# A change to a kernel

A Trainium2 kernel in raw Bass. Each change is traced through the code before it is run; then its result is given, and at the end why.

## The inputs

The reference program's inputs, by name, type and shape:

~~~text
x: float32 [16, 256, 512]
ctx_1024: float32 [16, 256, 256]
fside_BxSx2_0: float32 [16, 256, 2]
g_xattn: float32 [1]
g_ffn: float32 [1]
L0_xattn_Wq: float32 [512, 512]
L0_xattn_Wkv: float32 [256, 1024]
L0_xattn_Wout: float32 [512, 512]
L0_xattn_bout: float32 [512]
L0_ffn_gate_w: float32 [512, 8]
L0_ffn_up_w: float32 [512, 2048]
L0_ffn_down_w: float32 [2048, 512]
L0_ffn_expert_weight: float32 [512, 512]
L0_ffn_ln_gamma: float32 [512]
L0_ffn_ln_beta: float32 [512]
~~~

## The kernel

This version passes the check below. Parts that the changes do not touch are left out, as marked.

~~~python
from contextlib import ExitStack
import numpy as np
import concourse.bass as bass
from concourse import mybir
from concourse.alu_op_type import AluOpType as ALU
F32 = mybir.dt.float32
F32R = mybir.dt.float32r
ACT = mybir.ActivationFunctionType
AX = mybir.AxisListType
P = 128
B, S, D = 16, 256, 512
CD = 256
NH, HD = 32, 16
# ... lines 14 to 30 left out
INC = 16
Q_PARTS = (0, 1, 0)
K_PARTS = (0, 0, 1)
ROWS_A = 3 * HD
ROWS_B = ROWS_A + 2
STACK_DMAS = len(Q_PARTS) * 2
HALF_ROWS = P // 2
PAIR = P // (4 * HD)
PASSES = ((0, 0), (1, 0), (0, 1))
DELAY = 3
SCHEDULE = {
# ... lines 42 to 44 left out
    3: ("m1", "Q0"),
# ... lines 46 to 58 left out
BANK = {
    "X0": "P", "Q0": "P", "X1": "P", "Q1": "P", "qT0": "P", "qT1": "P", "V0": "P",
    "K0": "M", "m1": "M", "V1": "T", "kT0": "M", "K1": "M", "kT1": "M", "m0": "M",
    "b0": "T", "b1": "T", "O0": "T", "O1": "T",
}
LAG = {
    "X0": 2, "Q0": 2, "X1": 2, "Q1": 2, "qT0": 2, "qT1": 2, "K0": 2, "kT0": 2, "K1": 2, "kT1": 2,
    "m0": 1, "V1": 1, "V0": 1, "m1": 0,
# ... lines 67 to 82 left out
CUT = [x[:-1] for names in SCHEDULE.values() for x in names if x[-1] == "<"]
TWO_STEP = ("X0", "X1", "qT0", "qT1", "kT0", "kT1", "m0", "m1")
ROPES = ("K0", "Q0", "K1", "Q1")
R_AT = HALF_ROWS
R_ROWS = 2 * NH // 2
# ... lines 88 to 90 left out
def live(name, i):
    return not isinstance(i, int) or (2 if LAG[name] == 2 else 0) <= i + LAG[name] < B
def names_at(i, s):
    return FIRST.get(s, ()) if isinstance(i, int) and i == -1 else SCHEDULE[s]
def opened(name, b):
    return isinstance(b, int) and (name, b) in OPENING
def first_maxima(b, u):
    return isinstance(b, int) and b == 0 and u < STEPS - DELAY
def before(names, i):
    if isinstance(i, int):
# ... lines 101 to 108 left out
def last_logits(b, s):
    return isinstance(b, int) and b == B - 1 and s >= DELAY
def some(count):
    return not isinstance(count, int) or count > 0
def within(b):
    return not isinstance(b, int) or 0 <= b < B
def flamingo_gated(nc, x, ctxT, posT, g_x, g_f, wq, wkv, wout, bout, gate, up, down, wexp, gamma, beta, out):
# ... lines 116 to 119 left out
    with ExitStack() as stack:
# ... lines 121 to 156 left out
        st_q, st_k = [None, None], [None, None]
        st_q[0] = sb1("stq0", [P, STEPS, S], F32R)
# ... lines 159 to 171 left out
        st_q[1] = sb1("stq1", [P, STEPS, S], F32R)
# ... lines 173 to 184 left out
        den = under("den", [HALF_ROWS, S // 4])
        den_lo = sb1("den_lo", [HALF_ROWS, S // 4], F32R)
        den_hi = sb1("den_hi", [HALF_ROWS, S // 4], F32R)
# ... lines 188 to 193 left out
        mT = [t[0:NH // 2, :] for t in low]
# ... lines 195 to 201 left out
        ones = st_q[1][:, 0, :].bitcast(F32)
# ... lines 203 to 287 left out
        m_in = sem("m_in")
# ... lines 289 to 347 left out
        def stack_in(x, half, b):
            if opened(x + "T1", b) and b == 1:
                return second_in[x][half], STACK_DMAS * INC
            return st_in[x][half], STACK_DMAS * INC * (1 if isinstance(b, int) and b == 0 else b)
# ... lines 352 to 368 left out
        tile_at = {(B - 1, 5): 0, (B - 1, 8): 1, (B - 1, 11): 2, (B - 1, 14): 3}
        norm_at = {(i, s - 2): u for (i, s), u in tile_at.items()}
        split_at = {(B - 1, 6): 0, (B - 1, 9): 1, (B - 1, 12): 2, (B - 1, 15): 3}
        ahead_w = 6
        def planned(plan, i, s):
            return plan.get((i, s)) if isinstance(i, int) else None
        def w_at(m):
            return ffn_chunks[ahead_w + 3 * m:ahead_w + 3 * (m + 1)]
        def ffn_chunk(key):
            kind, m = key
            if kind == "up":
                return up_d[:, :, m * P:(m + 1) * P], [w[:, :, m * P:(m + 1) * P] for w in up_s]
            if kind == "dn":
                return down[m * P:(m + 1) * P, :], [w[:, m, :] for w in dn_s]
            return wexp[m * P:(m + 1) * P, :], [w[:, m, :] for w in ex_s]
        def raw2(k, key):
            r = y_s[:, k % 4, :]
            return r.rearrange("p (c n) -> p c n", c=KC) if key[0] == "up" else r
        def alone(eng):
            eng.sem_inc(passed, 1)
        block = stack.enter_context(nc.Block())
        def phase1(eng, iteration, ahead=0):
            for i in range(-1, 2):
                iteration(i, i)
            for i in range(2, B - 2 - 2 * ahead):
                iteration(i, i % 2)
            for i in range(B - 2 - 2 * ahead, B):
                iteration(i, i)
        @block.sync
        def _(sp):
            def load_x(b, t):
                n = b * TT + t
                if some(n - 1):
                    sp.wait_ge(xn_made, n - 1)
                alone(sp)
                sp.dma_start(xin[t][:], xt_d[n]).then_inc(x_in[t], INC)
            def load_ctx(b):
                if some(b):
                    sp.wait_ge(ctx_split, 2 * b)
                alone(sp)
                sp.dma_start(ctx_raw[:], ctx_d[b]).then_inc(ctx_in, INC)
            def load_stack(b, par, half, x):
                if some((b - 2) * STEPS + 8 * (half + 1)):
                    sp.wait_ge(b_done, (b - 2) * STEPS + 8 * (half + 1))
                    alone(sp)
                slots = slice(8 * half, 8 * half + 8)
                dst, parts, src = ((st_q[par], Q_PARTS) if x == "q" else (st_k[par], K_PARTS)) + (turned_tiles(x, b),)
                sp.wait_ge(*taken_of(x + "T1", b))
                alone(sp)
                for r, part in enumerate(parts):
                    for q in range(2):
                        row, low = 64 * q + r, HALF_ROWS * half + PAIR * HD * q
                        sp.dma_start(dst[row:row + ROWS_A - r:len(parts), slots, :].rearrange("d (l c) s -> d l (c s)", c=KC).bitcast(F32),
                                     src[part][low:low + PAIR * HD, :, :].rearrange("p c s -> p (c s)").bitcast(F32)
                                     ).then_inc(stack_in(x, half, b)[0], INC)
            def gather_den(b, h):
                sp.wait_ge(av_taken, GROUPS * b + GROUPS // 2 * (h + 1))
                if some(2 * b + h):
                    sp.wait_ge(rc_in, 2 * INC * (2 * b + h))
                    alone(sp)
                sp.dma_start(den[:, :], av_s[HD:P:32, GROUPS // 2 * h:GROUPS // 2 * (h + 1), :]
                             .rearrange("j g (r s) -> j (g r) s", r=4)).then_inc(den_in, INC)
            def scatter_recips(b, h):
                n = 2 * b + h
                sp.wait_ge(rc_made, 3 * (n + 1))
                if some(n):
                    freed, of = ("b0", b) if h else ("b1", b - 1)
                    sp.wait_ge(done[BANK[freed]], number(freed, of))
                alone(sp)
                for k, part in enumerate((den_hi, den_lo)):
                    sp.dma_start(recips[NH // 2 * k:NH // 2 * (k + 1), :].bitcast(F32), part[:, :].bitcast(F32)).then_inc(rc_in, INC)
            def move_av(b, h):
                sp.wait_ge(av_taken, GROUPS * b + GROUPS // 2 * (h + 1))
                last = b - 1 if h else b - 2
                if last >= 0:
                    sp.wait_ge(done[BANK["O1"]], number("O1", last))
                alone(sp)
                for j in range(MOVES):
                    sp.dma_start(numer(b, h)[j:P:4, :, :].rearrange("p c s -> p (c s)"),
                                 av_s[32 * j:32 * j + HD, GROUPS // 2 * h:GROUPS // 2 * (h + 1), :]
# ... lines 449 to 454 stand in the diff
                        sp.dma_start(st_q[par][row:row + 1, 8 * half:8 * half + 8, :].bitcast(F32),
                                     mT[part][q:NH // 2:2, :].bitcast(F32)).then_inc(m_in, INC)
            def load_residual(bt):
                for t in range(TT):
                    n = bt * TT + t
                    if some(bt):
                        sp.wait_ge(x1_out[t], INC * bt)
                    if isinstance(bt, int) and bt == 0:
                        sp.wait_ge(spread_made, 4)
                    alone(sp)
                    sp.dma_start(xres[t][:], xt_d[n]).then_inc(res_in[t], INC)
            def store_x1(b, t):
                sp.wait_ge(taken[BANK[f"O{t}"]], number(f"O{t}", b))
                alone(sp)
                sp.dma_start(x1_d[b * TT + t], xres[t][:]).then_inc(x1_out[t], INC)
            def iteration(i, par):
                if isinstance(i, int) and i < 0:
                    return
                b2, b1, bt = i + 2, i + 1, i - 1
                ending = isinstance(i, int) and i == B - 1
                late = isinstance(i, int) and i >= B - 2
                if ending:
                    first_tiles()
                if late:
                    gather_den(bt, 1)
                if within(b1) and not opened("kT1", b1):
                    load_stack(b1, (par + 1) % 2, 1, "k")
                if within(bt) and not late:
# ... lines 483 to 497 stand in the diff
                        scatter_recips(bt, 1)
                if within(b1) and not opened("kT1", b1):
                    load_stack(b1, (par + 1) % 2, 1, "q")
                if within(i + 3):
                    load_x(i + 3, 0)
                    load_x(i + 3, 1)
                    load_ctx(i + 3)
                if ending:
                    first_rest()
                gather_den(i, 0)
                move_av(i, 0)
                if ending:
                    for key in ffn_chunks[4:6]:
                        load_w(key)
                if within(b2):
                    load_stack(b2, par % 2, 0, "k")
                if within(bt):
                    store_x1(bt, 0)
                if within(b1):
                    load_max(b1, (par + 1) % 2, 0)
                if within(b2):
                    load_stack(b2, par % 2, 0, "q")
                scatter_recips(i, 0)
                if ending:
                    load_w(ffn_chunks[6])
            def load_raw(start, end):
                for k in range(start, end):
                    sp.dma_start(raw1[k], chunks[k][0]).then_inc(w_raw[k], INC)
            def load_w(key):
                k = chunk_no[key]
                if k >= W1 + 4:
                    sp.wait_ge(f_lo, k - W1 - 3)
                sp.dma_start(raw2(k, key), ffn_chunk(key)[0]).then_inc(f_raw[k % 4], INC)
            def first_tiles():
                sp.wait_ge(b_done, STEPS * (B - 1))
                sp.wait_ge(roped, len(ROPES) * B)
                sp.wait_ge(taken[BANK["qT1"]], number("qT1", B - 1))
                for x in "qk":
                    for half in range(2):
                        sp.wait_ge(*stack_in(x, half, B - 1))
                sp.wait_ge(taken[BANK["V0"]], number("V0", B - 1))
                for t in range(TT):
                    sp.wait_ge(x1_out[t], INC * (BLK // S))
                for u in range(UT):
                    sp.dma_start(first_fx[u][:], x1_d[u]).then_inc(first_in[u], INC)
            def first_rest():
                sp.dma_start(g_gamma[:], gamma.partition_broadcast(P)).then_inc(f_small, INC)
                sp.dma_start(g_beta[:], beta.partition_broadcast(P)).then_inc(f_small, INC)
                sp.dma_start(gt_raw[:], gate.rearrange("(c p) e -> p c e", p=P)).then_inc(f_small, INC)
            load_x(0, 0)
            sp.dma_start(pos_s, posT).then_inc(pos_in, INC)
            load_raw(0, CC)
            load_ctx(0)
            load_x(0, 1)
            load_raw(CC, EARLY)
            sp.wait_ge(ones_made, 1)
            for i in range(2):
                for q in range(2):
                    row = 64 * q + ROWS_A
                    sp.dma_start(st_k[i][row:row + 2, :, :].bitcast(F32),
                                 ones[row:row + 2, :].unsqueeze(1).to_broadcast([2, STEPS, S])).then_inc(k_ones, INC)
            load_x(1, 0)
            load_ctx(1)
            sp.dma_start(g_att[:], g_x.partition_broadcast(P)).then_inc(small_in, INC)
            sp.dma_start(g_ffn[:], g_f.partition_broadcast(P)).then_inc(small_in, INC)
            sp.dma_start(gbout[:], bout.partition_broadcast(P)).then_inc(small_in, INC)
            load_raw(EARLY, W1)
            load_x(1, 1)
            sp.wait_ge(k_ones, 4 * INC)
            for half in range(2):
                for x in "kq":
                    load_stack(0, 0, half, x)
            load_x(2, 0)
            load_x(2, 1)
            load_ctx(2)
            for x in "kq":
                load_stack(1, 1, 0, x)
            load_max(0, 0, 0)
            for x in "kq":
                load_stack(1, 1, 1, x)
            phase1(sp, iteration, ahead=1)
# ... lines 579 to 582 left out
            move_av(B - 1, 1)
            scatter_recips(B - 1, 1)
# ... lines 585 to 588 left out
            def fblock(j, first_block=False, last=False):
# ... lines 590 to 607 left out
                elif not last:
# ... lines 609 to 619 left out
        def _(pool):
# ... lines 621 to 629 left out
            def make_spread():
# ... lines 631 to 639 left out
                rows = slice(R_AT, R_AT + R_ROWS)
                nc.gpsimd.tensor_copy(low[1][rows, :], xres[1][rows, 0:S]).then_inc(spread_made, 1)
# ... lines 642 to 668 left out
            def iteration(i, par):
                b2, bt = i + 2, i - 1
                prepares = within(b2) and not opened("K0", b2)
# ... lines 672 to 674 left out
                if isinstance(i, int) and i == B - 1:
                    inv_std(NT + 1)
                if within(bt):
                    rest_av(bt, 0)
                if prepares:
                    rope_sum(b2, "Q0")
                ending = isinstance(i, int) and i == B - 1
                if ending:
                    inv_std(NT + 2)
                if within(bt):
                    if isinstance(i, int) and bt == 0:
                        pool.wait_ge(bias_made, 1)
                    for t in range(TT):
                        pool.wait_ge(res_in[t], INC * (bt + 1))
# ... lines 689 to 691 left out
                if within(bt):
                    rest_av(bt, 1)
                if prepares:
                    rope_sum(b2, "Q1")
                if within(i + 3):
                    inv_std((i + 3) * TT + 1)
                    split_ctx(i + 3, (par + 1) % 2)
                if ending:
# ... lines 700 to 724 left out
            phase1(pool, iteration, ahead=1)
# ... lines 726 to 751 left out
        def _(act):
# ... lines 753 to 760 left out
            def job(name, i, par):
                if not live(name, i) or (name not in TWO_STEP and name[0] != "V"):
                    return
                b, par, bank = i + LAG[name], (par + LAG[name]) % 2, BANK[name]
                psum = {"P": pP, "M": pM, "T": pT}[bank]
                evacuate(name, b, par, psum[:, :], taken[bank] if name[0] == "V" else hi_made[bank])
            def evacuate(name, b, par, psum, made):
# ... lines 768 to 776 left out
                elif name[0] == "m":
                    if some(2 * b + t):
                        act.wait_ge(m_in, 4 * INC * (2 * b + t))
                    nc.scalar.copy(mT[0][:], psum[0:NH // 2, 0:S]).then_inc(made, 1)
                elif name[0] == "X":
                    nc.scalar.copy(xnT[0][:], turned_psum).then_inc(made, 1)
                else:
                    if some(b) and t == 0 and not opened(name, b):
                        for half in range(2):
                            act.wait_ge(*stack_in(name[0], half, b - 1))
# ... lines 787 to 808 left out
            def turned(j, par, u):
                act.wait_ge(x_done, (UT + 2) * j + u + 1)
                src = pX0 if isinstance(j, int) and j == 0 else pX
                nc.scalar.copy(fT[par][0][:, :, u * P:(u + 1) * P],
                               src.rearrange("p (c s) -> p c s", c=KC)).then_inc(x_hi, 1)
            def iteration(i, par):
                for s in range(STEPS):
                    last = isinstance(i, int) and i == B - 1
                    for name in names_at(i, s - 1) if s else names_at(i - 1, STEPS - 1):
                        if name[-1] != "<" and not (last and s == 4 and name == "m1"):
                            job(name, i if s else i - 1, par if s else par + 1)
                    if last and s == 3:
                        job("m1", i, par)
                    if within(i):
                        if isinstance(i, int) and i == 0 and s == 0:
                            act.wait_ge(w_lo, W1 - CC - 2)
                        if isinstance(i, int) and i == 0 and s in (1, 2):
                            for half in range(2):
                                act.wait_ge(*stack_in("kq"[s - 1], half, 1))
# ... lines 828 to 833 left out
                    if s in VALUES and within(i):
                        take_av(i, VALUES[s])
                    elif s == 0 and within(i - 1):
                        take_av(i - 1, GROUPS - 1)
                    if s in ROUNDED and within(i - 1):
# ... lines 839 to 843 left out
                if isinstance(i, int) and i == B - 1:
# ... lines 845 to 852 left out
            for n, (name, b) in enumerate(OPENING):
# ... lines 854 to 865 left out
                for value in OPENING_VALUES.get((name, b), ()):
                    job(value, -1, -1)
            later_setup()
            phase1(act, iteration)
            def fblock(j, par, first_block=False, last=False):
                for m in range(MC):
# ... lines 872 to 879 left out
                    elif some(UT * j):
# ... lines 881 to 897 left out
            def expert_out(j, par, u):
                act.wait_ge(e_done, UT * j + u + 1)
                act.wait_ge(route_made, j + 1)
                if isinstance(j, int) and j == 0:
# ... lines 902 to 912 left out
        def _(pe):
# ... lines 914 to 916 left out
            def product(dst, lhs, rhs, chunks_, half=None):
                low = chunks_ // 2 if half == 1 else 0
                high = chunks_ // 2 if half == 0 else chunks_
# ... lines 920 to 928 left out
            def job(name, i, par):
                name, half = (name[:-1], 0) if name[-1] == "<" else (name, 1 if name in CUT else None)
                if not live(name, i):
                    return
                b, par, bank = i + LAG[name], (par + LAG[name]) % 2, BANK[name]
                psum = {"P": pP, "M": pM, "T": pT}[bank]
                if half != 1:
                    if isinstance(b, int) and b == 0 and name in split_before:
                        pe.wait_ge(w_lo, split_before[name])
                    if some(number(name, b) - 1):
                        pe.wait_ge(taken[bank], number(name, b) - 1)
                last = compute(name, b, par, psum[:, :], half)
                if half != 0:
                    last.then_inc(done[bank], 1)
            def keep_awake(count):
                for _ in range(count):
                    nc.tensor.transpose(opening_banks[-1][:, 0:P], ident[:], ident[:])
            def opening():
                banks = len(opening_banks)
                for n, (name, b) in enumerate(OPENING):
                    keep_awake(AWAKE.get((name, b), 0))
                    if (name, b) == ("K0", 0):
                        pe.wait_ge(wk_lo, CC)
                    if (name, b) == ("Q0", 0):
                        pe.wait_ge(wk_lo, CC + 2)
                        pe.wait_ge(w_lo, split_before["Q0"])
                    if n >= banks:
                        pe.wait_ge(o_taken, n - banks + 1)
                    if name[0] == "Q":
                        pe.wait_ge(*taken_of("X" + name[-1], b))
                    compute(name, b, b, opening_banks[n % banks]).then_inc(o_done, 1)
                    for value in OPENING_VALUES.get((name, b), ()):
                        pe.wait_ge(o_taken, n - 1)
                        job(value, -1, -1)
                pe.wait_ge(o_taken, len(OPENING))
            def compute(name, b, par, psum, half=None):
                t = int(name[-1])
                if name[0] == "X":
                    pe.wait_ge(xn_made, TT * b + t + 1)
                    last = turn(psum, lambda c: xn[:, c * P:(c + 1) * P])
                elif name[0] == "Q":
                    last = product(psum, lambda a, c: xnT[a][:, c, :], lambda w, c: wq_s[w][:, c, :], KC, half)
                elif name[0] == "K":
                    pe.wait_ge(ctx_split, 2 * b + 2)
                    last = product(psum, lambda a, c: ctx_s[par][a][:, c, t * P:(t + 1) * P],
                                   lambda w, c: wk_s[w][:, c, :], CC, half)
                elif name[0] == "V":
                    last = product(psum, lambda a, c: ctx_s[par][a][:, c, t * P:(t + 1) * P],
                                   lambda w, c: wv_s[w][:, c, :], CC, half)
                elif name[0] == "O":
                    pe.wait_ge(at_lo, 2 * b + (1 if half == 0 else 2))
                    cut = slice(t * P, (t + 1) * P)
                    last = product(psum, lambda a, c: rest(b, c // 2)[:, c % 2, cut] if a else aT_hi[:, c, cut], lambda w, c: wo_s[w][:, c, :], KC, half)
                elif name[0] in "qk":
                    rope = name[0].upper() + name[-1]
                    pe.wait_ge(roped, len(ROPES) * b + ROPES.index(rope) + 1)
                    last = turn(psum, lambda c: rot_of(rope, b)[:, c * P:(c + 1) * P])
                elif name[0] == "m":
                    pe.wait_ge(max_done, STEPS * b + 8 * (t + 1))
                    for u in range(TT):
                        last = nc.tensor.transpose(psum[0:NH // 2, u * P:(u + 1) * P],
                                                   mneg[par][:, u, t * 16:(t + 1) * 16], ident[:])
                else:
                    if isinstance(b, int) and b == 0:
                        pe.wait_ge(spread_made, 4)
                    pe.wait_ge(rc_in, 2 * INC * (2 * b + t + 1))
                    alone(pe)
                    for c in range(2):
                        last = nc.tensor.matmul(psum[:, c * S:(c + 1) * S], spread[:, c, :], recips,
                                                start=True, stop=True)
                return last
            def logits_a(b, par, s):
                if s % 8 == 0:
                    for x in "kq":
                        pe.wait_ge(*stack_in(x, s // 8, b))
                        alone(pe)
                two = first_maxima(b, s)
                if some(STEPS * b + s - (1 if two else 0)):
                    pe.wait_ge(max_done, STEPS * b + s - (1 if two else 0))
                psum = pB if two and s % 2 else pA
                for t in range(TT):
                    for q in range(2):
                        rows = slice(64 * q, 64 * q + ROWS_A)
                        last = nc.tensor.matmul(psum[:, q, t * S:(t + 1) * S], st_q[par][rows, s, t * P:(t + 1) * P],
                                                st_k[par][rows, s, :], start=True, stop=True)
# ... lines 1014 to 1020 stand in the diff
                elif some(STEPS * b + s):
                    pe.wait_ge(exp_done, STEPS * b + s - (1 if two else 0))
                psum = pA if two and s % 2 else pB
                for t in range(TT):
                    for q in range(2):
                        rows = slice(64 * q, 64 * q + ROWS_B)
                        last = nc.tensor.matmul(psum[:, q, t * S:(t + 1) * S], st_k[par][rows, s, t * P:(t + 1) * P],
                                                st_q[par][rows, s, :], start=True, stop=True)
                last.then_inc(b_done, 1)
            def times_v(b, par, g):
                pe.wait_ge(exp_done, STEPS * b + 2 * g + 2)
                if g == 0:
                    pe.wait_ge(taken[BANK["V0"]], number("V0", b))
                if some(GROUPS * b + g):
                    pe.wait_ge(av_taken, GROUPS * b + g)
                for t in range(TT):
                    for j in range(4):
                        last = nc.tensor.matmul(pO[32 * j:32 * j + HD + 1, 0:S], v_s[par][:, t, 4 * g + j, :],
                                                probs[:, (2 * g + j // 2) % 4, j % 2, t, :],
                                                start=(t == 0), stop=(t == TT - 1))
                last.then_inc(av_done, 1)
            def turned(j, u):
                n = UT * j + u
                pe.wait_ge(fxn_made, n + 1)
                start = isinstance(j, int) and j == 0
                if start and u == 0:
                    pe.wait_ge(p_taken, total("P"))
                if some((UT + 2) * j + u):
                    pe.wait_ge(x_taken, (UT + 2) * j + u)
                tile = first_fx[u] if start else fx
                turn(pX0 if start else pX, lambda c: tile[:, c * P:(c + 1) * P]).then_inc(x_done, 1)
            def iteration(i, par):
                for s in range(STEPS):
                    if s >= DELAY and within(i + 1):
                        logits_a(i + 1, (par + 1) % 2, s - DELAY)
                    elif s < DELAY and within(i):
                        logits_a(i, par % 2, STEPS - DELAY + s)
                    ahead = ("m1",) if isinstance(i, int) and i == B - 1 and s == 3 else ()
                    for name in ahead:
                        job(name, i, par)
                    if within(i):
                        logits_b(i, par % 2, s)
                    if s in VALUES and within(i):
                        times_v(i, par % 2, VALUES[s])
                    elif s == 0 and within(i - 1):
                        times_v(i - 1, (par + 1) % 2, GROUPS - 1)
                    for name in names_at(i, s):
                        if name not in ahead:
                            job(name, i, par)
                    if planned(tile_at, i, s) is not None:
                        turned(0, planned(tile_at, i, s))
            opening()
            phase1(pe, iteration)
            def routing(j, par):
                pe.wait_ge(x_taken, (UT + 2) * j + UT)
                for c in range(KC):
                    for w in range(2):
                        last = nc.tensor.matmul(pX[0:2 * NEXP, :], gt_s[:, c, :], fT[par][w][:, c, :],
                                                start=(c == 0 and w == 0), stop=(c == KC - 1 and w == 1))
                last.then_inc(x_done, 1)
            def routing_turned(j):
                pe.wait_ge(x_taken, (UT + 2) * j + UT + 1)
                alone(pe)
                for u in range(UT):
                    last = nc.tensor.transpose(pX[:, 2 * u * NEXP:2 * (u + 1) * NEXP], gl[:, u * P:(u + 1) * P],
                                               ident[0:2 * NEXP, 0:2 * NEXP])
                last.then_inc(x_done, 1)
            def hidden(j, par, m, first_block):
                a = MC * j + m
                if some(a - 1):
                    pe.wait_ge(relu_made, a - 1)
                if m == 0:
                    pe.wait_ge(x_taken, (UT + 2) * j + UT)
                if first_block:
                    pe.wait_ge(f_lo, chunk_no["up", m] - W1 + 1)
                product(pU[m % 2], lambda x_, c: up_s[x_][:, c, m * P:(m + 1) * P],
                        lambda w, c: fT[par][w][:, c, :], KC).then_inc(u_done, 1)
            def shared(j, chunks_, first_block, tiles=range(UT)):
                pe.wait_ge(hid_lo, MC * j + chunks_[-1] + 1)
                if chunks_[0] == 0 and some(UT * j):
# ... lines 1101 to 1121 left out
            def fblock(j, par, first_block=False, last=False):
                for m in range(MC):
                    if first_block and m == 0:
                        job("b0", B, B)
# ... lines 1126 to 1134 left out
                    if first_block and m == 3:
                        job("O0<", B, B)
                        job("O0", B, B)
                    if first_block and m == 4:
                        job("O1<", B, B)
                        job("O1", B, B)
                    if 1 <= m < MC - 1:
                        shared(j, (m - 1,), first_block)
                    if first_block and m == 2:
                        job("b1", B, B)
# ... lines 1145 to 1156 left out
        def _(dve):
# ... lines 1158 to 1170 left out
            def turns_and_rest():
# ... lines 1172 to 1178 left out
                for k, part in enumerate((hi_pi, two_pi - hi_pi)):
                    dve.wait_ge(setup, 3 + k)
                    nc.vector.scalar_tensor_tensor(ang, turns, -part, ang, ALU.mult, ALU.add).then_inc(setup, 1)
# ... lines 1182 to 1200 left out
            def job(name, i):
                if not live(name, i) or name[0] == "V":
                    return
                b, bank = i + LAG[name], BANK[name]
                psum = {"P": pP, "M": pM, "T": pT}[bank]
                if name in TWO_STEP:
                    dve.wait_ge(hi_made[bank], number(name, b, two_step=True))
                else:
                    dve.wait_ge(done[bank], number(name, b))
                evacuate(name, b, psum[:, :], taken[bank])
            def evacuate(name, b, psum, freed):
# ... lines 1212 to 1218 left out
                elif name[0] in "qk":
# ... lines 1220 to 1223 left out
                elif name[0] in "QK":
# ... lines 1225 to 1235 left out
                elif name[0] == "m":
                    nc.vector.tensor_tensor(mT[1][:], psum[0:NH // 2, 0:S], mT[0][:].bitcast(F32),
                                            ALU.subtract).then_inc(freed, 1)
                elif name[0] == "O":
# ... lines 1240 to 1246 left out
                    nc.vector.tensor_tensor(tile, psum.rearrange("p (c s) -> p c s", c=2), tile,
                                            ALU.mult).then_inc(freed, 1)
            def reciprocals(b, h):
                n = 2 * b + h
                dve.wait_ge(den_in, INC * (n + 1))
                alone(dve)
                d = den[:, :]
                nc.vector.reciprocal(d, d).then_inc(rc_made, 1)
                dve.wait_ge(rc_made, 3 * n + 1)
                nc.vector.tensor_copy(den_hi[:, :], d).then_inc(rc_made, 1)
                dve.wait_ge(rc_made, 3 * n + 2)
                nc.vector.tensor_tensor(den_lo[:, :], d, den_hi[:, :].bitcast(F32), ALU.subtract).then_inc(rc_made, 1)
            def split(key):
                k = chunk_no[key]
                dve.wait_ge(w_hi, k + 1)
                hi, lo = ffn_chunk(key)[1]
                nc.vector.tensor_tensor(lo, raw2(k, key), hi.bitcast(F32), ALU.subtract).then_inc(f_lo, 1)
            def norm_in(n, count, between=()):
                tile = first_fx[n] if isinstance(n, int) and n < UT else fx
                if tile is fx and not (isinstance(n, int) and n == 0):
                    dve.wait_ge(fx_in, INC * (n - UT + 1))
                else:
                    dve.wait_ge(first_in[n], INC)
                mean_var(tile[:], NT + count)
                for step in between:
                    step()
                normalise(tile[:], tile[:], NT + count).then_inc(fxn_made, 1)
            def turned(j, par, u):
                dve.wait_ge(x_hi, UT * j + u + 1)
                cut = slice(u * P, (u + 1) * P)
                src = pX0 if isinstance(j, int) and j == 0 else pX
                nc.vector.tensor_tensor(fT[par][1][:, :, cut], src.rearrange("p (c s) -> p c s", c=KC),
                                        fT[par][0][:, :, cut].bitcast(F32), ALU.subtract).then_inc(x_taken, 1)
            def scale_affine():
                nc.vector.tensor_scalar(g_gamma[:], g_gamma[:], g_ffn[:, 0:1], None, ALU.mult).then_inc(gb_made, 1)
                nc.vector.tensor_scalar(g_beta[:], g_beta[:], g_ffn[:, 0:1], None, ALU.mult).then_inc(gb_made, 1)
            def split_gate():
                dve.wait_ge(f_small, 3 * INC)
                dve.wait_ge(gt_hi, 1)
                nc.vector.tensor_tensor(gt_s[:, :, NEXP:2 * NEXP], gt_raw[:], gt_s[:, :, 0:NEXP].bitcast(F32),
                                        ALU.subtract).then_inc(gt_lo, 1)
            def ln_statistics(b, t):
                dve.wait_ge(x_in[t], INC * (b + 1))
                mean_var(xin[t][:], TT * b + t + 1)
            def ln_apply(b, t):
                if some(TT * b + t):
                    freed, of = ("X0", b) if t else ("X1", b - 1)
                    dve.wait_ge(*done_of(freed, of))
                normalise(xn[:], xin[t][:], TT * b + t + 1).then_inc(xn_made, 1)
            def maxima(b, par, u):
                dve.wait_ge(a_done, STEPS * b + u + 1)
                psum = pB if first_maxima(b, u) and u % 2 else pA
                nc.vector.tensor_reduce(
                    mneg[par][:, :, 2 * u:2 * u + 2].rearrange("p t q -> p q t"),
                    psum[:, :, :].rearrange("p q (t k) -> p q t k", t=TT), AX.X, ALU.max,
                    negate=True).then_inc(max_done, 1)
            def iteration(i, par):
                for s in range(STEPS):
                    if s >= DELAY and within(i + 1):
                        maxima(i + 1, (par + 1) % 2, s - DELAY)
                    elif s < DELAY and within(i):
                        maxima(i, par % 2, STEPS - DELAY + s)
                    for name in names_at(i, s - 1) if s else names_at(i - 1, STEPS - 1):
                        if name[-1] != "<" and not (isinstance(i, int) and i == B - 1 and s == 4 and name == "m1"):
                            job(name, i if s else i - 1)
                    first = isinstance(i, int) and i == -1
                    if first and s == 0:
                        dve.wait_ge(gates_made, 2)
                        nc.vector.tensor_scalar(gbout[:], gbout[:], g_att[:, 0:1], None,
                                                ALU.mult).then_inc(bias_made, 1)
                    if s == 2 and within(i + 2) and not first:
                        ln_statistics(i + 2, 1)
                    elif s == 3 and within(i + 2) and not first:
                        ln_apply(i + 2, 1)
                    elif s == 14 and within(i + 3):
                        ln_statistics(i + 3, 0)
                    elif s == 15 and within(i + 3):
                        ln_apply(i + 3, 0)
                    last = isinstance(i, int) and i == B - 1
                    plan = LATE_RECIPROCALS if isinstance(i, int) and i >= B - 2 else RECIPROCALS
# ... lines 1327 to 1333 stand in the diff
                    if planned(split_at, i, s) is not None:
                        split(ffn_chunks[planned(split_at, i, s)])
            ln_statistics(0, 0)
            angles()
            ln_apply(0, 0)
            turns_and_rest()
            split_weights(0, CC)
            two_step = 0
            for n, (name, b) in enumerate(OPENING):
                if name in TWO_STEP:
                    two_step += 1
                    dve.wait_ge(o_hi, two_step)
                else:
                    dve.wait_ge(o_done, n + 1)
                evacuate(name, b, opening_banks[n % len(opening_banks)], o_taken)
                if (name, b) == ("X0", 0):
                    split_weights(CC, CC + 2)
                    ln_statistics(0, 1)
                    dve.wait_ge(tables, 2)
                elif (name, b) == ("K0", 0):
                    ln_apply(0, 1)
                elif (name, b) == ("X1", 0):
                    ln_statistics(1, 0)
                elif (name, b) == ("kT0", 0):
                    ln_apply(1, 0)
                elif (name, b) == ("X0", 1):
                    ln_statistics(1, 1)
                elif (name, b) == ("qT0", 0):
                    ln_apply(1, 1)
            phase1(dve, iteration, ahead=1)
            job("O1", B - 1)
            split_gate()
            dve.wait_ge(av_done, GROUPS * B)
            def sum_y(j, tiles=range(UT)):
                for u in tiles:
                    dve.wait_ge(tile_done, UT * j + u + 1)
                    dve.wait_ge(e_taken, UT * j + u + 1)
                    nc.vector.tensor_tensor(y_s[:, u, :], acc[u], y_s[:, u, :], ALU.add).then_inc(y_made, 1)
            def centre_y(j, u, count):
                n = UT * j + u
                y = y_s[:, u, :]
                dve.wait_ge(y_made, n + 1)
                mean_var(y, NT + count)
                dve.wait_ge(mv_made, NT + count)
                nc.vector.scalar_tensor_tensor(y, y, meanvar[:, 0:1], g_gamma[:], ALU.subtract,
                                               ALU.mult).then_inc(z_made, 1)
            def norm_y(j, u, count):
                n = UT * j + u
                y = y_s[:, u, :]
                centre_y(j, u, count)
                dve.wait_ge(z_made, n + 1)
                dve.wait_ge(rstd_made, NT + count)
                dve.wait_ge(fres_made, n + 1)
                nc.vector.scalar_tensor_tensor(y, y, rstd[:, 0:1], fres[u][:], ALU.mult,
                                               ALU.add).then_inc(out_made, 1)
            def fblock(j, par, first_block=False, last=False):
                done = 2 * UT * j
                if not first_block:
                    sum_y(j - 1)
                for m in range(MC):
                    a = MC * j + m
                    r = relu[m % 2]
                    if first_block and m == 0:
                        for key in ffn_chunks[4:ahead_w]:
                            split(key)
                    dve.wait_ge(hid_hi, a + 1)
                    nc.vector.tensor_tensor(r[:], r[:], r[:], ALU.mult).then_inc(sq_made, 1)
                    dve.wait_ge(sq_made, a + 1)
                    nc.vector.tensor_tensor(hid[m % 2][1][:], r[:], hid[m % 2][0][:].bitcast(F32),
                                            ALU.subtract).then_inc(hid_lo, 1)
                    if m == 3:
                        dve.wait_ge(x_done, (UT + 2) * j + UT + 2)
                        halves = pX[:, 0:2 * UT * NEXP].rearrange("p (u w e) -> p u e w", u=UT, w=2)
                        nc.vector.tensor_reduce(glT[:], halves, AX.X, ALU.add).then_inc(x_taken, 1)
                        dve.wait_ge(x_taken, (UT + 2) * j + UT + 2)
                        alone(dve)
                        for u in range(UT):
                            last_op = nc.vector.max(top[:, u, :], glT[:, u, :])
                        last_op.then_inc(top_made, 1)
                        dve.wait_ge(top_made, j + 1)
# ... lines 1414 to 1422 left out
                    if first_block:
                        if m == 0:
                            job("b0", B)
                            reciprocals(B - 1, 1)
                        if m == 2:
                            job("b1", B)
                        if m == 3:
                            job("O0", B)
                        if m == 4:
                            job("O1", B)
# ... lines 1433 to 1480 left out
~~~

## The check

Each version is built for the chip and then run in the instruction-level simulator with its race detector on. The run must end, and the outputs must be finite and agree with the reference within bounds. A version can fail by a data race, a semaphore race, a deadlock, NaN or inf, wrong values, a read of memory that it has not written, or a refusal by the build. The simulator fills memory that was never written with NaN and refuses most reads of bytes that still belong to an earlier tile. The race detector takes semaphore waits and drains, with what follows from them, as order. Queue order serves between TensorE's matmuls and transposes, except in the row-tile case below; on another engine it does not order a compute instruction's write after an earlier compute instruction's read, whatever the distance. It also counts as data races, when nothing orders them, two engines on one PSUM bank and 32-partition quadrant, reads included; two matmuls from different row tiles of one tiling mode into one bank and quadrant; and two Pool instructions in which different Q7 cores both read or both write the same 16 partitions, the cores being counted from each operand's start partition. A wait on an engine's compute instruction covers its earlier compute instructions. Most reads of SBUF or PSUM bytes last written under another tensor's name are refused, padding included.

## Change 1, to the kernel above

~~~diff
--- before.py
+++ after.py
@@ -449,6 +449,12 @@
                                  .rearrange("d g s -> d (g s)")).then_inc(moved[h], INC)
             def load_max(b, par, half):
                 sp.wait_ge(taken[BANK[f"m{half}"]], number(f"m{half}", b))
+                if half and isinstance(b, int) and b == B - 1:
+                    for part in range(2):
+                        row = ROWS_A + part
+                        sp.dma_start(st_q[par][row:row + HALF_ROWS + 1:HALF_ROWS, 8 * half:8 * half + 8, :].bitcast(F32),
+                                     mT[part].rearrange("(l q) s -> q l s", q=2).bitcast(F32)).then_inc(m_in, INC)
+                    return
                 for part in range(2):
                     for q in range(2):
                         row = 64 * q + ROWS_A + part
@@ -483,15 +489,19 @@
                     gather_den(bt, 1)
                 if within(bt - 1):
                     store_x1(bt - 1, 1)
-                if within(bt):
-                    move_av(bt, 1)
                 if ending:
                     for key in ffn_chunks[:4]:
                         load_w(key)
-                if late:
+                if late and not ending:
                     scatter_recips(bt, 1)
+                if within(bt) and (ending or not late):
+                    move_av(bt, 1)
                 if within(i):
                     load_max(i, par % 2, 1)
+                if ending:
+                    scatter_recips(bt, 1)
+                elif late:
+                    move_av(bt, 1)
                 if within(bt):
                     load_residual(bt)
                     if not late:
@@ -1014,7 +1024,8 @@
                 last.then_inc(a_done, 1)
             def logits_b(b, par, s):
                 if s % 8 == 0:
-                    pe.wait_ge(m_in, 4 * INC * (2 * b + s // 8 + 1))
+                    rows = 2 if s and isinstance(b, int) and b == B - 1 else 4
+                    pe.wait_ge(m_in, 4 * INC * (2 * b + s // 8) + rows * INC)
                 two = last_logits(b, s)
                 if two and s == DELAY:
                     pe.wait_ge(max_done, STEPS * B)
@@ -1327,7 +1338,7 @@
                     if s in plan and within(i - plan[s]) and not (last and s == 3):
                         reciprocals(i - plan[s], plan[s])
                     if planned(norm_at, i, s) is not None:
-                        ahead = (lambda: reciprocals(B - 2, 1), lambda: job("m1", B - 1)) if s == 3 else ()
+                        ahead = (lambda: job("m1", B - 1), lambda: reciprocals(B - 2, 1)) if s == 3 else ()
                         norm_in(planned(norm_at, i, s), planned(norm_at, i, s) + 1, ahead)
                     if planned(tile_at, i, s) is not None:
                         turned(0, 0, planned(tile_at, i, s))
~~~

### Trace

**Step 1. The hunks.**
- `load_max`: for half 1 of b = B-1 = 15, four DMAs become two. They write `st_q[par]` rows 48/112 and 49/113, slots 8 to 15, read `mT[part]` through a new `rearrange`, and raise `m_in` by 2·INC instead of 4·INC.
- SP `iteration`: `move_av(bt, 1)`, `scatter_recips(bt, 1)` and `load_max(i, par % 2, 1)` change places at i = 14 and i = 15. Semaphores: `moved[1]`, `rc_in`, `m_in`, and the waits inside each helper.
- PE `logits_b`: the `m_in` threshold at s = 0 and s = 8.
- DVE at s = 3 of the last iteration: `job("m1", B - 1)` now precedes `reciprocals(B - 2, 1)`. Buffers: `mT[1]`, `den`, `den_hi`, `den_lo`.

**Step 2. Destination shape of the new DMA.**
ROWS_A = 3·16 = 48 and HALF_ROWS = 64. For part 0, `row:row + HALF_ROWS + 1:HALF_ROWS` is 48:113:64, which gives rows 48 and 112. For part 1 it is 49:114:64, rows 49 and 113. The old loop wrote `64 * q + ROWS_A + part`: 48 and 112, 49 and 113. The same rows result. The destination shape is [2, 8, 256]; dim 0 steps 64 partitions and the later dims stay within a row. The destination is sound.

**Step 3. Source shape and its partition steps.**
`mT = [t[0:NH // 2, :] for t in low]` gives a [16, 256] view of an SBUF tile. `mT[part].rearrange("(l q) s -> q l s", q=2)` yields [2, 8, 256], so the element counts agree. In terms of steps, q moves one partition with count 2, l moves two partitions with count 8, and s moves one element with count 256. Dim 0 is q, and dim 1, l, steps whole partitions.

Is such an operand addressed as written? The old source was `mT[part][q:NH // 2:2, :]`, with its eight partitions in dim 0 (step 2). Only there did the partition walk live in dim 0. The Trainium skill's page on DMA says that an SBUF-side pattern whose non-leading dim steps whole partitions builds and runs but mis-addresses: the partition comes from dim 0 only, and later steps are applied inside that partition's row. The exemption it names is a destination walked through a DGE shape register; this is a plain source. It also says that neuron-cc rejects only the plain transposed form. Here dim 0 still steps exactly one row, so a refusal is possible but not what that rule predicts.

**Step 4. Following the bytes.**
The evacuations write `mT[0][:]` and `mT[1][:]` from `psum[0:NH // 2, 0:S]`, 256 F32 values per partition. The slices `low[1][rows, :]` and `xres[1][rows, 0:S]` in `make_spread` have matching widths, so a row of `low` is S elements, 1024 bytes. With l stepping two rows inside a partition, partition q is read at byte offsets 0, 2048, 4096, up to 14336, each for 1024 bytes.
- l = 0 reads `mT[part]` row q, which is right (q = 0 or 1).
- l = 1 reads bytes 2048 to 3071 past the start, outside the 1024-byte row.
- l = 7 reads 14336 to 15359.

Seven of eight slots on each destination row therefore receive whatever other tensors hold in partitions 0 and 1. Which tensors lie there is left out (the allocation lines), so it cannot be said whether each was written. In either case these are not bytes of `low[part]`: they were last written under another name, or not at all, or carry unordered writes.

**Step 5. When it is reached.**
The branch `if half and isinstance(b, int) and b == B - 1` is taken from `load_max(i, par % 2, 1)` at i = 15. `phase1(sp, iteration, ahead=1)` calls the last iterations with plain integers, so it is reached on every run. Could the bytes go unused? `logits_b` reads `rows = slice(64 * q, 64 * q + ROWS_B)` with ROWS_B = 50, so rows 48, 49, 112 and 113 feed the matmuls for s = 8 to 15. They are used, and wrong maxima would reach the exponentials of batch 15.

**Step 6. The `m_in` counts.**
Every earlier load adds 4·16 = 64. Before (15, 1) there have been 2·15 + 1 = 31 loads, 1984 in all. The new one adds 32, making 2016. `logits_b(15, s = 8)` waits for 64·(30 + 1) + 32 = 2016. At s = 0, `rows = 2 if s and ...` gives 4, hence 64·30 + 64 = 1984. For b = 0, s = 8 it is 64·1 + 64 = 128, as before. ACT's m branch for (15, 1) waits for 64·31 = 1984, all full loads. The later `rows = slice(...)` rebinding comes after the wait. These counts agree.

**Step 7. SP reorder at i = 14: does it deadlock?**
The order is now `scatter_recips(13, 1)`, `load_max(14, ·, 1)`, `move_av(13, 1)`. `load_max` waits for m1 of b = 14, which has LAG 0 and sits at slot 3 of PE's iteration 14; ACT and DVE take it at s = 4. Does m1(14) need `moved[1]` of b = 13? PE's m branch waits only on `max_done`, besides `taken["M"]`. Among the users of those moves are `rest_av(bt, 1)` on Pool and the O jobs, which follow b1. O has lag -1, as `job("O0", B, B)` finishing the last batch indicates, and its exact slot is left out. `move_av(13, 1)` itself needs `av_taken` 112, and it needs O1 of b = 12 from the preceding iteration. No printed line forms a cycle.

**Step 8. SP reorder at i = 15 with the DVE swap.**
The order is `move_av(14, 1)`, `load_max(15, ·, 1)`, `scatter_recips(14, 1)`. The move waits for `av_taken` 8·14 + 8 = 120, the group taken by ACT at s = 0, and for O1 of b = 13. `load_max` waits for m1(15): PE issues it ahead at s = 3, ACT copies at s = 3, and DVE subtracts as the first `between` step. Then `reciprocals(14, 1)` waits for `den_in` 16·30, which `gather_den(14, 1)` supplies earlier on SP. `scatter_recips` waits for `rc_made` 90, which those three instructions complete.

b1 of b = 14 waits for `rc_in` 32·30, now after m1; m1 itself does not wait on it. The order is consistent on all three queues.

**Step 9. New overlap from the swap.**
`reciprocals` writes `den`, `den_hi` and `den_lo`; m1 writes `mT[1]`. The chain by `rc_made` inside `reciprocals` is unchanged, and `scatter_recips` still waits on it and on the freeing b0. m1's `hi_made` wait remains in the DVE `job`. Whether `under("den", ...)` overlays `low` is left out; no printed line shows it.

**Step 10. Weighing.**
Counts, waits and reorderings hold up. The source `"(l q) s -> q l s"` does not: its second dim walks partitions, so seven eighths of each read falls past the 1024-byte row of `low[part]` into other tensors' bytes. This happens on every schedule, and the read comes before any wrong value could be compared, so a refused read is the forecast. Less likely are a refusal of the pattern at build, wrong values, or a simulator that takes the flat view and passes.

Verdict before the run: it reads memory that it has not written, or goes out of bounds (chance of passing: 27 in 100).

### Result

The version was refused by the build.

~~~text
AssertionError: Cannot rearrange SBTensorHandle or PSumTensorHandle across different partitions
  line 588, in _: phase1(sp, iteration, ahead=1)
  line 396, in phase1: iteration(i, i)
  line 500, in iteration: load_max(i, par % 2, 1)
  line 456, in load_max: mT[part].rearrange("(l q) s -> q l s", q=2).bitcast(F32)).then_inc(m_in, INC)
~~~

## Trying a fix

Step 3 found this fault: at line 456 `"(l q) s -> q l s"` puts the partitions of `mT[part]` in two dims, which the build refuses. The repair must supply sixteen rows already in q-major order, so `maxima` has to write that half of `mneg` as eight columns per q.

~~~diff
--- before.py
+++ after.py
@@ -454,5 +454,5 @@
                         row = ROWS_A + part
                         sp.dma_start(st_q[par][row:row + HALF_ROWS + 1:HALF_ROWS, 8 * half:8 * half + 8, :].bitcast(F32),
-                                     mT[part].rearrange("(l q) s -> q l s", q=2).bitcast(F32)).then_inc(m_in, INC)
+                                     mT[part][:].bitcast(F32)).then_inc(m_in, INC)
                     return
                 for part in range(2):
@@ -1308,6 +1308,9 @@
                 dve.wait_ge(a_done, STEPS * b + u + 1)
                 psum = pB if first_maxima(b, u) and u % 2 else pA
+                cols = slice(2 * u, 2 * u + 2)
+                if isinstance(b, int) and b == B - 1 and u >= 8:
+                    cols = slice(8 + u, 17 + u, 8)
                 nc.vector.tensor_reduce(
-                    mneg[par][:, :, 2 * u:2 * u + 2].rearrange("p t q -> p q t"),
+                    mneg[par][:, :, cols].rearrange("p t q -> p q t"),
                     psum[:, :, :].rearrange("p q (t k) -> p q t k", t=TT), AX.X, ALU.max,
                     negate=True).then_inc(max_done, 1)
~~~

For batch 15, slots 8 to 15 write columns 16 to 23 for q = 0 and 24 to 31 for q = 1, so the transpose gives rows 8q + l. The source [16, 256] then matches [2, 8, 256] in element order, as `load_stack` already pairs [32, 1024] with [16, 2, 1024]. The columns stay within the half that `max_done` guards. Left-out readers of `mneg` or waits on the full `m_in` total remain the risk, with the reordered queue; passing is more likely than not. Chance of passing: 76 in 100.

The patched version passed the check.

The run confirms that the patched version builds and passes the whole check; it was not run on a chip. The patch cures the fault for the check and keeps both DMAs and every reordering, giving up only one `mneg` column order for all batches. "The repair must supply" and "`maxima` has to write" are too strong: the sliced sources of the old loop also build, at the price of four DMAs. No hunk was tested alone.

## Why change 1 failed

By `mT = [t[0:NH // 2, :] for t in low]`, axis 0 of each `mT[part]` is the partition axis of an on-chip tensor. The rule that decides the case is the builder's own: such a handle may not be rearranged so that its partition axis is split and part of it becomes a later dim. Before the change, the slice `mT[part][q:NH // 2:2, :]` kept its eight partitions in dim 0.

On a chip. The build refuses this version, so no program exists and nothing reaches a chip.

The trace in hindsight. Step 3 found the guilty operand, "dim 1, l, steps whole partitions", but then set the build aside: a refusal was "possible but not what that rule predicts". It took the DMA page's remark on what neuron-cc rejects as covering the builder's own `rearrange`. That remark concerns a later compiler; the builder's check runs when the line executes. The printed clue is that every other printed SBUF rearrange with a known layout keeps the partition axis whole and first, and the old loop avoided the split by slicing `q:NH // 2:2`.

Step 4's byte walk (0, 2048, up to 14336) and step 10's refused read therefore describe a program never built. Step 6's numbers recount correctly, and the patched version keeps them: 31 loads, 1984, 2016. Steps 7 to 9 named no second fault; the reordering and the DVE swap stay in the patched version, which passes.

To carry over. When a change in raw Bass merges DMAs by rearranging an SBUF view (an `SBTensorHandle`), check whether the pattern splits the partition axis and moves part of it to a later dim: the builder refuses that, whereas a strided slice of dim 0 is accepted.
